# A change to a kernel

A Trainium2 kernel in Tile. Each change is traced through the code before it is run; then its result is given, and at the end why.

## The inputs

From the reference program:

~~~python
kernel_name = 'mk_xattn_seq_d1_seqx_r4_088bf2'
_drawn_inputs = setup_inputs
def setup_inputs(seed: int=0):
    np.random.seed(seed)
    _w = jnp.asarray
    def _rec_inputs():
        import jax
        import jax.numpy as jnp
        _rk = jax.random.key(seed)
        x = -0.000719 + 1.001 * jax.random.normal(jax.random.fold_in(_rk, 1), (8, 112, 320), jnp.float32)
        _lenS = 112 - jax.random.randint(jax.random.fold_in(_rk, 7), (8,), 0, max(1, 112 // 4) + 1, jnp.int32)
        _lenS2 = 375 - jax.random.randint(jax.random.fold_in(_rk, 8), (8,), 0, max(1, 375 // 4) + 1, jnp.int32)
        _ctx_2048P = jax.random.normal(jax.random.fold_in(_rk, 11), (8, 16, 512), jnp.float32)
        _ctx_2048c = jax.random.dirichlet(jax.random.fold_in(_rk, 511), 0.3 * jnp.ones((16,), jnp.float32), (8, 375))
        _ctx_2048t = jnp.einsum('bsk,bkd->bsd', _ctx_2048c, _ctx_2048P)
        _ctx_2048t = _ctx_2048t * jax.lax.rsqrt(jnp.mean(jnp.square(_ctx_2048t)) + 1e-12) * 0.953939
        ctx_2048 = 0.00257118 + 0.99863 * (_ctx_2048t + 0.3 * jax.random.normal(jax.random.fold_in(_rk, 611), (8, 375, 512), jnp.float32))
        fside_S_0 = jax.random.uniform(jax.random.fold_in(_rk, 12), (112,), jnp.float32, 0.0, 0.999706)
        return (x, ctx_2048, fside_S_0)
    x, ctx_2048, fside_S_0 = _rec_inputs()
    def _L0_xattn_setup():
        import jax, jax.numpy as jnp
        import numpy as np
        HEADS = 20
        NUM_TOKENS = 4
        IP_SCALE = 1.0
        SEM_SCALE = 0.5
        RESCALE = 1.0
        EPS = 1e-12
        def _l2norm(x, axis=-1):
            n = jnp.sqrt(jnp.sum(x * x, axis=axis, keepdims=True))
            return x / jnp.maximum(n, EPS)
        key = jax.random.key(seed)
        ks = jax.random.split(key, 10)
        B, S, C = (2, 256, 320)
        T, E = (81, 512)
        inp = {'hidden_states': jax.random.normal(ks[0], (B, S, C), jnp.float32), 'encoder_hidden_states': jax.random.normal(ks[1], (B, T, E), jnp.float32), 'spatial_mask': jax.random.uniform(ks[2], (S,), jnp.float32), 'W_q': jax.random.normal(ks[3], (C, C), jnp.float32) * C ** (-0.5), 'W_k': jax.random.normal(ks[4], (E, C), jnp.float32) * E ** (-0.5), 'W_v': jax.random.normal(ks[5], (E, C), jnp.float32) * E ** (-0.5), 'W_k_ip': jax.random.normal(ks[6], (E, C), jnp.float32) * E ** (-0.5), 'W_v_ip': jax.random.normal(ks[7], (E, C), jnp.float32) * E ** (-0.5), 'W_out': jax.random.normal(ks[8], (C, C), jnp.float32) * C ** (-0.5), 'b_out': jnp.zeros((C,), jnp.float32)}
        return inp
    _L0_xattn_all = _L0_xattn_setup()
    _L0_xattn_in = {k: v for k, v in _L0_xattn_all.items() if k in ('W_q', 'W_k', 'W_v', 'W_k_ip', 'W_v_ip', 'W_out', 'b_out')}
    del _L0_xattn_all
    return {'x': x, 'ctx_2048': ctx_2048, 'fside_S_0': fside_S_0, 'L0_xattn_W_q': _L0_xattn_in['W_q'], 'L0_xattn_W_k': _L0_xattn_in['W_k'], 'L0_xattn_W_v': _L0_xattn_in['W_v'], 'L0_xattn_W_k_ip': _L0_xattn_in['W_k_ip'], 'L0_xattn_W_v_ip': _L0_xattn_in['W_v_ip'], 'L0_xattn_W_out': _L0_xattn_in['W_out'], 'L0_xattn_b_out': _L0_xattn_in['b_out']}
def setup_inputs(seed=0):
    import zlib
    import numpy as np
    out = dict(_drawn_inputs(seed))
    spreads = {'L0_xattn_b_out': (0.0, 0.1)}
    factors = {}
    for name, (base, spread) in spreads.items():
        noise = np.random.default_rng([zlib.crc32(name.encode()), seed]).standard_normal(out[name].shape)
        drawn = base * np.exp(spread * noise) if base else spread * noise
        out[name] = jnp.asarray(drawn.astype(out[name].dtype))
    for name, factor in factors.items():
        out[name] = (out[name] * factor).astype(out[name].dtype)
    return out
~~~

## The kernel

This version passes the check below. Parts that the changes do not touch are left out, as marked.

~~~python
from contextlib import ExitStack
import concourse.bass as bass
import concourse.tile as tile
from concourse import mybir
from concourse.masks import make_identity
from concourse._compat import with_exitstack
F32 = mybir.dt.float32
AF = mybir.ActivationFunctionType
ALU = mybir.AluOpType
AX = mybir.AxisListType
HEADS = 20
NIP = 4
SEM_SCALE = 0.5
EPS = 1e-12
@with_exitstack
def kernel_body(
    ctx: ExitStack,
    tc: tile.TileContext,
    x: bass.AP,
    ehs: bass.AP,
    smask: bass.AP,
    w_q: bass.AP,
# ... lines 23 to 29 left out
):
    nc = tc.nc
    P = 128
    B, S, C = x.shape
    T, E = ehs.shape[1:]
    H = HEADS
    D = C // H
    TT = T - NIP
    NT = (T + P - 1) // P
    TP = NT * P
    NE = E // P
    HC = P // D
    NC = (C + P - 1) // P
    CP = NC * P
    FULL = C // P
    REST = C - FULL * P
    RG = 32
    HN = H * NIP
    VW = NIP + 1 + D
    UW = TT + VW
    UV = UW - D
    SCALE = D ** -0.5
    N = B * NIP
    LEAD = 2
    GROUP = 4
    NG = H // GROUP
    BLK = TP // RG
    QN = P // RG
    WC = [UW - c * P for c in range(NT)]
    GCOL = [sum(WC[:c]) for c in range(NT + 1)]
    GW = GCOL[NT]
    UCOL = QN * GW
    assert (H, D, NC, NT, P) == (20, 16, 3, 3, 128) and RG == 2 * D
    groups = [[i * HC + 2 * a + r for a in range(GROUP)] for i in range(2) for r in range(2)]
    groups.append([2 * HC + a for a in range(GROUP)])
    const = ctx.enter_context(tc.tile_pool(name="const", bufs=1))
    io = ctx.enter_context(tc.tile_pool(name="io", bufs=2))
    work = ctx.enter_context(tc.tile_pool(name="work", bufs=2))
    small = ctx.enter_context(tc.tile_pool(name="small", bufs=3))
    dram = ctx.enter_context(tc.tile_pool(name="dram", bufs=2, space=bass.MemoryType.DRAM))
    ps_qd = ctx.enter_context(tc.tile_pool(name="ps_qd", bufs=4, space=bass.MemoryType.PSUM))
    ps_sc = ctx.enter_context(tc.tile_pool(name="ps_sc", bufs=2, space=bass.MemoryType.PSUM))
    ps_mm = ctx.enter_context(tc.tile_pool(name="ps_mm", bufs=2, space=bass.MemoryType.PSUM))
    turn = []
    pools = {"mm": ps_mm, "sc": ps_sc, "qd": ps_qd}
    def bank(name, spare=False):
        tag = turn.pop(0) if turn else "sc" if spare else "mm"
        return pools[tag].tile([P, 512], F32, tag=tag, name=name)
    engines = {mybir.EngineType.PE, mybir.EngineType.SP, mybir.EngineType.DVE}
    ctx.enter_context(tc.manual_schedule(engines=engines))
    prologue = ctx.enter_context(ExitStack())
    prologue.enter_context(tc.manual_schedule())
    x_sb = const.tile([S, B, C], F32, tag="x_sb", name="x_sb")
    wq_sb = const.tile([P, NC, CP], F32, tag="wq_sb", name="wq_sb")
    wk_sb = const.tile([P, NE, CP], F32, tag="wk_sb", name="wk_sb")
    wv_sb = const.tile([P, NE, C + REST], F32, tag="wv_sb", name="wv_sb")
    wip = work.tile([P, UCOL], F32, tag="u", name="wip")
    wkip_sb = wip[:, : NE * CP].rearrange("p (e f) -> p e f", f=CP)
    wvip_sb = wip[:, NE * CP : NE * (CP + C)].rearrange("p (e f) -> p e f", f=C)
    wo_sb = const.tile([P, NC, C], F32, tag="wo_sb", name="wo_sb")
    ip_sb = const.tile([N, E], F32, tag="ip_sb", name="ip_sb")
    sm_sb = const.tile([S, 1], F32, tag="sm_sb", name="sm_sb")
    bias_sb = const.tile([S, C], F32, tag="bias_sb", name="bias_sb")
    def load_channels(eng, t, w):
        eng.dma_start(t[:, :FULL, :C], w[: FULL * P, :].rearrange("(i p) f -> p i f", p=P))
        eng.dma_start(t[:REST, FULL, :C], w[FULL * P :, :])
    def load_embed(eng, t, w):
        eng.dma_start(t[:, :, :C], w.rearrange("(p e) f -> p e f", e=NE))
    def spread(eng, t):
        v = t[:, :, FULL * P :].rearrange("p k (a r d) -> p k a r d", r=2, d=D)
        for a in (3, 2, 1):
            eng.tensor_copy(v[:, :, a, 0, :], v[:, :, a // 2, a % 2, :])
        eng.memset(v[:, :, :, 1, :], 0.0)
    def chunk(t, e):
        return t.rearrange("t (p e) -> t e p", e=NE)[:, e, :]
    def load_ctx(b):
        ct = io.tile([P, NT, E], F32, tag="ct", name=f"ct_{b}")
        if b >= LEAD:
            v = ct.rearrange("p c e -> p (c e)").rearrange("p (j f) -> p j f", f=P)
            full = TT // RG
            nc.gpsimd.memset(v[:, full, :], 0.0)
            for a in range(QN):
                nc.sync.dma_start(
                    v[a * RG : (a + 1) * RG, :full, :],
                    ehs[b, : full * RG, a * P : (a + 1) * P].rearrange("(j i) f -> i j f", i=RG),
                )
            for a in range(QN):
                nc.sync.dma_start(
                    v[a * RG : a * RG + TT - full * RG, full, :],
                    ehs[b, full * RG : TT, a * P : (a + 1) * P],
                )
            return v
        for c in range(NT):
            rows = min(P, T - c * P)
            some = rows - rows % 16
            nc.sync.dma_start(ct[:some, c, :], ehs[b, c * P : c * P + some, :])
            if some < rows:
                nc.sync.dma_start(ct[some:rows, c, :], ehs[b, c * P + some : c * P + rows, :])
        return ct
    loaded = {0: load_ctx(0)}
    nc.scalar.dma_start(ip_sb, ehs[:, TT:, :])
    wv_in = work.tile([P, BLK, P], F32, tag="xgT", name="wv_in")
    wv_in = wv_in.rearrange("p j k -> p (j k)")[:, : NE * C].rearrange("p (e f) -> p e f", f=C)
    load_embed(nc.sync, wv_in, w_v)
    nc.sync.dma_start(x_sb[:, 0, :], x[0])
    load_channels(nc.sync, wq_sb, w_q)
    load_embed(nc.sync, wk_sb, w_k)
    loaded[1] = load_ctx(1)
    ident = const.tile([P, P], F32, tag="ident", name="ident")
    make_identity(nc, ident)
    nc.gpsimd.memset(wq_sb[REST:, FULL, :], 0.0)
    half = const.tile([P, P], F32, tag="half", name="half")
    nc.gpsimd.memset(half, 1.0)
    for q in range(QN):
        nc.gpsimd.memset(half[q * RG : (q + 1) * RG, q * RG : (q + 1) * RG], 0.5)
    hmask = const.tile([P, HC], F32, tag="hmask", name="hmask")
    nc.vector.tensor_reduce(
        hmask, ident.rearrange("p (h d) -> p h d", d=D), AX.X, ALU.add
    )
    nc.vector.tensor_scalar_mul(hmask, hmask, SCALE)
    emask = const.tile([P, 2], F32, tag="emask", name="emask")
    nc.vector.tensor_reduce(
        emask, hmask.rearrange("p (g r) -> p r g", r=2), AX.X, ALU.add
    )
    ug = const.tile([P, GCOL[NT]], F32, tag="ug", name="ug")
    for c in range(NT):
        nc.gpsimd.memset(ug[:, GCOL[c + 1] - D - 1 : GCOL[c + 1] - D], 1.0)
        nc.gpsimd.memset(ug[:, GCOL[c + 1] - D : GCOL[c + 1]], 0.0)
    NX = 2
    x_ring = []
    for i in range(NX):
        xt = const.tile([P, QN, TP], F32, tag=f"xg_{i}", name=f"xg_{i}")
        nc.gpsimd.memset(xt, 0.0)
        x_ring.append(xt)
    attn_ring = []
    for i in range(2):
        attn_ring.append(const.tile([S, CP], F32, tag=f"attn_{i}", name=f"attn_{i}"))
    k3 = const.tile([P, NT, GROUP, 2, D], F32, tag="k3", name="k3")
    def more_constants():
        nc.gpsimd.memset(k3[:, :, :, 1, :], 0.0)
        nc.gpsimd.memset(wo_sb[REST:, FULL, :], 0.0)
        for at in attn_ring:
            nc.gpsimd.memset(at[:, C:], 0.0)
    ipT = const.tile([P, NE, N], F32, tag="ipT", name="ipT")
    ipnT = const.tile([P, NE, N], F32, tag="ipnT", name="ipnT")
    kip = const.tile([P, NC, N], F32, tag="kip", name="kip")
    kipb = const.tile([P, NC, HC, NIP], F32, tag="kipb", name="kipb")
    vipd = dram.tile([N, C], F32, tag="vipd", name="vipd", bufs=1)
    vipx = dram.tile([2, H, NIP, C], F32, tag="vipx", name="vipx", bufs=1)
    def order_values():
        wv_by = wv_sb[:, :, :C].rearrange("p e (a g d) -> p e a g d", g=NG, d=D)
        for i in range(FULL):
            nc.vector.tensor_copy(
                wv_by[:, :, :, 2 * i : 2 * i + 2, :],
                wv_in[:, :, i * P : (i + 1) * P].rearrange("p e (a r d) -> p e a r d", r=2, d=D),
            )
        nc.vector.tensor_copy(
            wv_by[:, :, :, 2 * FULL, :],
            wv_in[:, :, FULL * P :].rearrange("p e (a d) -> p e a d", d=D),
        )
    def normalised_prompts():
        sq = work.tile([N, E], F32, tag="ipn", name="ipsq", bufs=1)
        ss = small.tile([N, 1], F32, tag="ipss", name="ipss", bufs=1)
        nc.vector.tensor_tensor_reduce(
            out=sq, in0=ip_sb, in1=ip_sb, scale=1.0, scalar=0.0, op0=ALU.mult, op1=ALU.add,
            accum_out=ss,
        )
        nc.vector.tensor_scalar_max(ss, ss, EPS * EPS)
        rn = small.tile([N, 1], F32, tag="iprn", name="iprn", bufs=1)
        nc.scalar.activation(rn, ss, AF.Sqrt)
        nc.vector.reciprocal(rn, rn)
        ipn = work.tile([N, E], F32, tag="ipn", name="ipn", bufs=1)
        nc.vector.tensor_scalar(ipn, ip_sb, rn, 0.5, op0=ALU.mult, op1=ALU.mult)
        yield
        for src, dst, n in ((ipn, ipnT, "n"), (ip_sb, ipT, "r")):
            ps = bank(f"ps_ipT{n}")
            for e in range(NE):
                nc.tensor.transpose(
                    ps[:, e * N : (e + 1) * N], chunk(src, e), ident[:N, :N]
                )
# ... lines 210 to 213 left out
    def prompt_projections():
        spread(nc.gpsimd, wkip_sb)
        for i in range(NC):
            ps = bank(f"ps_kip{i}")
            for e in range(NE):
                nc.tensor.matmul(
                    ps[:, :N],
                    wkip_sb[:, e, i * P : (i + 1) * P],
# ... lines 222 to 226 left out
            nc.vector.tensor_tensor(
                kipb[:, i],
                kip[:, i, :NIP].unsqueeze(1).to_broadcast([P, HC, NIP]),
                hmask.unsqueeze(2).to_broadcast([P, HC, NIP]),
                ALU.mult,
            )
            yield
        ps = bank("ps_vip")
        for e in range(NE):
            nc.tensor.matmul(
                ps[:N, :C], ipT[:, e, :], wvip_sb[:, e, :], start=(e == 0), stop=(e == NE - 1)
            )
        vip = work.tile([N, C], F32, tag="vip", name="vip", bufs=1)
# ... lines 240 to 243 left out
    queries = {}
    pairs = [[0]] + [list(range(b, min(b + 2, B))) for b in range(1, B, 2)]
    def project_queries(bs):
        n = len(bs)
        xT = work.tile([P, NC, 2 * S], F32, tag="xT", name=f"xT_{bs[0]}", bufs=1)
        qm = work.tile([P, NC, 2, 2 * S], F32, tag="qm", name=f"qm_{bs[0]}", bufs=2)
        qT = const.tile([P, NC, S], F32, tag="qT", name="qT") if bs[0] == 0 else None
        for j, b in enumerate(bs):
            queries[b] = (qT, qm, j)
        nc.gpsimd.memset(xT[REST:, FULL, :], 0.0)
        for i in range(NC):
            cn = min(P, C - i * P)
            if bs[0] == 0:
                ps = ps_qd.tile([P, 512], F32, tag="qd", name=f"ps_x_0_{i}")
            else:
                ps = bank(f"ps_x_{bs[0]}_{i}", spare=bs[0] > 1 and i > 0)
            for j, b in enumerate(bs):
                nc.tensor.transpose(
                    ps[:cn, j * S : (j + 1) * S], x_sb[:, b, i * P : i * P + cn], ident[:S, :S]
                )
            nc.scalar.copy(xT[:cn, i, : n * S], ps[:cn, : n * S])
            yield
        for i in range(NC):
            ps = bank(f"ps_q_{bs[0]}_{i}")
            for j in range(NC):
                nc.tensor.matmul(
                    ps[:, : n * S],
                    wq_sb[:, j, i * P : (i + 1) * P],
# ... lines 272 to 274 left out
                )
            for r in range(2 if i < FULL else 1):
                nc.vector.tensor_scalar_mul(
                    qm[:, i, r, : n * S], ps[:, : n * S], emask[:, r : r + 1]
# ... lines 279 to 282 left out
    st = {}
    def load_next(b):
        if 2 <= b < B:
            loaded[b] = load_ctx(b)
    def begin(b):
        s = st[b] = dict(ct=loaded.pop(b))
        s["ctxT"] = work.tile([P, NE, TP], F32, tag="ctxT", name=f"ctxT_{b}")
        if b < LEAD:
            nc.gpsimd.memset(s["ctxT"][:, :, T:], 0.0)
        s["kT"] = work.tile([P, NC, T], F32, tag="kT", name=f"kT_{b}")
        s["k3"] = k3
        s["vd"] = dram.tile([TP, C], F32, tag="vd", name=f"vd_{b}")
        s["u"] = work.tile([P, UCOL], F32, tag="u", name=f"u_{b}")
        s["vr"] = work.tile([P, BLK, NG, D], F32, tag="vr", name=f"vr_{b}")
        s["ipl"] = work.tile([S, H, NIP], F32, tag="ipl", name=f"ipl_{b}")
        s["ss"] = work.tile([S, H], F32, tag="ss", name=f"ss_{b}")
        s["pvs"] = work.tile([S, H, VW], F32, tag="pvs", name=f"pvs_{b}")
        s["vip"] = work.tile([S, NIP, H, D], F32, tag="vipb", name=f"vip_{b}")
    def region(b, c):
        u = st[b]["u"].rearrange("p (q w) -> p q w", w=GW)
        return u[:, :, GCOL[c] : GCOL[c + 1]]
    def prompts_behind(b):
        nc.gpsimd.tensor_copy(
            st[b]["ctxT"][:, :, TT:T], ipnT[:, :, b * NIP : (b + 1) * NIP]
        )
    def transposed_context(b):
        begin(b)
        s = st[b]
        ct, ctxT = s["ct"], s["ctxT"]
        if b >= LEAD:
            for c in range(NT):
                some = slice(c * QN, (c + 1) * QN)
                nc.vector.transpose(
                    ctxT[:, :, c * P : (c + 1) * P].rearrange("p e (j i) -> p j e i", i=RG),
                    ct[:, some, :].rearrange("p j (k e) -> p j e k", e=NE),
                )
                if c == NT - 1:
                    prompts_behind(b)
                yield
            return
        for c in range(NT):
            rows = min(P, TT - c * P)
            ps = bank(f"ps_c_{b}_{c}")
            for e in range(NE):
                nc.tensor.transpose(
                    ps[:, e * P : e * P + rows],
                    chunk(ct[:, c, :], e)[:rows],
                    ident[:rows, :rows],
                )
            o = ctxT[:, :, c * P : c * P + rows]
            i = ps.rearrange("p (e t) -> p e t", t=P)[:, :, :rows]
            if c % 2 and b < 1:
                nc.vector.tensor_copy(o, i)
            else:
                nc.scalar.copy(o, i)
            yield
    def awake(n, end=False):
        ps = bank(f"ps_w_{n}", spare=not end)
        for _ in range(n):
            nc.tensor.matmul(ps[:, :P], ident, ident, start=True, stop=True)
    def first_gram():
        ctxT = st[0]["ctxT"]
        banks = []
        for c in range(NT):
            banks.append(ps_qd.tile([P, 512], F32, tag="qd", name=f"ps_g_0_{c}"))
            if c == NT - 1:
                nc.gpsimd.tensor_copy(ctxT[:, :, TT:T], ipnT[:, :, :NIP])
            c0, c1 = c * P, min(c * P + P, T)
            for r in range(c + 1):
                for e in range(NE):
                    nc.tensor.matmul(
                        banks[r][:, c0 - r * P : c1 - r * P],
                        ctxT[:, e, r * P : (r + 1) * P],
                        ctxT[:, e, c0:c1],
                        start=(e == 0),
                        stop=(e == NE - 1),
                    )
                if c == NT - 1:
                    doubled(banks[r], r)
                yield
    def doubled(ps, c):
        t0 = c * P
        k = min(P, TT - t0)
        g = ug[:, GCOL[c] : GCOL[c] + T - t0]
        nc.scalar.mul(g, ps[:, : T - t0], 2.0)
        nc.gpsimd.tensor_tensor(g[:, :k], g[:, :k], half[:, :k], ALU.mult)
    def gram(b):
        ctxT = st[b]["ctxT"]
        for c in range(NT):
            t0 = c * P
            ps = bank(f"ps_g_{b}_{c}")
            for e in range(NE):
                nc.tensor.matmul(
                    ps[:, : T - t0],
                    ctxT[:, e, t0 : t0 + P],
                    ctxT[:, e, t0:T],
                    start=(e == 0),
                    stop=(e == NE - 1),
                )
            doubled(ps, c)
            yield
    def gram_to_groups(b, blocks):
        for q in blocks:
            for a in range(GROUP):
                nc.sync.dma_start(
                    st[b]["u"][a * RG : (a + 1) * RG, q * GW : (q + 1) * GW],
                    ug[q * RG : (q + 1) * RG, :],
                )
    def keys(b):
        s = st[b]
        if b > 0:
            nc.gpsimd.tensor_copy(s["kT"][:, :, TT:], kip[:, :, b * NIP : (b + 1) * NIP])
        for i in range(NC):
            ps = bank(f"ps_k_{b}_{i}", spare=0 < b < B - 1 and i == FULL)
            if 0 < b < B - 1 and i == FULL:
                for c in range(NT):
                    rows = min(P, TT - c * P)
                    nc.tensor.transpose(
                        ps[:, c * P : c * P + rows],
                        s["k3"][:rows, c].rearrange("p a r d -> p (a r d)"),
                        ident[:rows, :rows],
                    )
                nc.scalar.copy(s["kT"][:, i, :TT], ps[:, :TT])
                yield
                return
            for e in range(NE):
                nc.tensor.matmul(
                    ps[:, :TT],
                    wk_sb[:, e, i * P : (i + 1) * P],
                    s["ctxT"][:, e, :TT],
                    start=(e == 0),
                    stop=(e == NE - 1),
# ... lines 415 to 417 left out
    def last_keys(b, ps):
        s = st[b]
        for e in range(NE):
            if e == NE // 2:
                yield
            nc.tensor.matmul(
                ps[:, :TT],
                wk_sb[:, e, FULL * P :],
                s["ctxT"][:, e, :TT],
                start=(e == 0),
                stop=(e == NE - 1),
# ... lines 429 to 431 left out
    def values(b):
        s = st[b]
        s["vext"] = work.tile([P, NT, C + REST], F32, tag="vext", name=f"vext_{b}", bufs=1)
        ctxT, vext = s["ctxT"], s["vext"]
        w = C + REST if 0 < b < B - 1 else C
        for c in range(NT):
            ps = bank(f"ps_v_{b}_{c}")
            for e in range(NE):
                nc.tensor.matmul(
                    ps[:, :w],
                    ctxT[:, e, c * P : (c + 1) * P],
                    wv_sb[:, e, :w],
                    start=(e == 0),
                    stop=(e == NE - 1),
                )
            nc.scalar.copy(vext[:, c, :w], ps[:, :w])
            if w > C and c == NT - 1:
                nc.gpsimd.tensor_copy(
                    s["k3"][:, :, :, 0, :],
                    vext[:, :, C:].rearrange("p c (a d) -> p c a d", d=D),
                )
            yield
    def values_to_dram(b, eng, c0=0, c1=NT):
        eng.dma_start(
            st[b]["vd"][c0 * P : c1 * P].rearrange("(c p) x -> p c x", p=P),
            st[b]["vext"][:, c0:c1, :C],
        )
    def values_to_groups(b):
        s = st[b]
        w = NG * D
        for a in range(GROUP):
            nc.sync.dma_start(
                s["vr"][a * RG : (a + 1) * RG].rearrange("p j g d -> p j (g d)"),
                s["vd"][:, a * w : (a + 1) * w].rearrange("(j i) x -> i j x", i=RG),
            )
    def prompt_values(b):
        nc.sync.dma_start(
            st[b]["vip"].rearrange("p n h d -> p (n h d)"),
            vipd[b * NIP : (b + 1) * NIP, :].rearrange("n c -> (n c)").partition_broadcast(S),
        )
    def prompt_values_by_head():
        nc.sync.dma_start(
            vipx,
            vipd[N - 2 * NIP :, :]
            .rearrange("(b n) c -> b n c", n=NIP)
            .unsqueeze(1)
            .to_broadcast([2, H, NIP, C]),
        )
    def load_prompt_values_by_head():
        t = io.tile([P, NT, E], F32, tag="ct", name="bd")
        st[B - 1]["xb"] = t[:S, 2, :C]
        bd = t[:HN, :2, :CP]
        nc.sync.dma_start(bd[:, :, :C], vipx.rearrange("b h n c -> (h n) b c"))
        return bd
    def own_channels(bd):
        nc.gpsimd.memset(bd[:, :, C:], 0.0)
        v = bd[:, :, :C].rearrange("p b (h d) -> p b h d", d=D)
        for sign, base in ((1, 0), (-1, NIP - 1)):
            nc.gpsimd.affine_select(
                out=v,
                in_=v,
# ... lines 493 to 497 left out
            )
    def placed(b, g, chunks=range(NT)):
        s = st[b]
        for c in chunks:
            nc.gpsimd.tensor_copy(
                region(b, c)[:, :, UV - c * P :], s["vr"][:, c * QN : (c + 1) * QN, g, :]
            )
    def prompt_logits(b):
        s = st[b]
        qT = queries[b][0]
        ps = bank(f"ps_ip_{b}")
        for i in range(NC):
            heads = slice(0, HC, 1) if i < FULL else slice(0, HC, 2)
            hn = min(HC, H - i * HC)
            nc.tensor.matmul(
                ps[:S, i * HC * NIP : (i * HC + hn) * NIP],
                qT[:, i, :],
# ... lines 515 to 520 left out
    def scores(b, g, a, early=False, ps=None):
# ... lines 522 to 524 left out
        if early and (g + a // 2) % 2:
            ps = ps_qd.tile([P, 512], F32, tag="qd", name=f"ps_s_{b}_{g}_{a}")
        elif ps is None:
            ps = ps_sc.tile([P, 512], F32, tag="sc", name=f"ps_s_{b}_{g}_{a}")
        w = T if b > 0 else TT
        nc.tensor.matmul(
            ps[:S, :w],
            qm[a * RG : (a + 1) * RG, i, r, j * S : (j + 1) * S],
            s["kT"][a * RG : (a + 1) * RG, i, :w],
            start=True,
            stop=True,
        )
        s["sc", g, a] = ps
    def probabilities(b, g, a):
        s = st[b]
        ps = s.pop(("sc", g, a))
        nmx = small.tile([S, 1], F32, tag="nmx", name=f"nmx_{b}_{g}_{a}", bufs=4)
        nc.vector.tensor_reduce(nmx, ps[:S, :TT], AX.X, ALU.max, negate=True)
        if ("p", g) not in s:
            s["p", g] = work.tile([S, GROUP, TT], F32, tag="p", name=f"p_{b}_{g}", bufs=4)
# ... lines 545 to 548 left out
        xg = x_ring[(b * NG + g) % NX]
        rows = xg[a * RG : a * RG + S // QN, :, :TT]
        if (b, g, a) == (B - 1, NG - 1, 1):
            s["third"] = rows, p
            return
        nc.sync.dma_start(rows, p)
        if "third" in s:
            nc.scalar.dma_start(*s.pop("third"))
    def transposed(b, g, j0=0, j1=BLK):
        xg = x_ring[(b * NG + g) % NX]
        if j1 < j0 + 1:
            return
        if ("xT", g) not in st[b]:
            st[b]["xT", g] = work.tile([P, BLK, P], F32, tag="xgT", name=f"xgT_{b}_{g}")
        xT = st[b]["xT", g]
        n = BLK // (2 if b == B - 1 or (b, g) == (0, 0) or j1 - j0 < BLK else 1)
        for j in range(j0, j1, n):
            nc.vector.transpose(
                xT[:, j : j + n].rearrange("p j (k q) -> p q j k", q=QN),
                xg[:, :, j * RG : (j + n) * RG].rearrange("p q (j k) -> p q j k", k=RG),
            )
    def product(b, g, j, heads):
        s = st[b]
        xT = s["xT", g]
        banks = s["qd", g]
        c, q = j // QN, j % QN
        for a in heads:
            nc.tensor.matmul(
                banks[a][:S, j * RG : UW],
                xT[a * RG : (a + 1) * RG, j, :S],
                region(b, c)[a * RG : (a + 1) * RG, q, q * RG :],
                start=(j == 0),
                stop=(j == BLK - 1),
            )
    def products_in(b, g, tags):
        st[b]["qd", g] = [
            pools[tag].tile([P, 512], F32, tag=tag, name=f"ps_qd_{b}_{g}_{a}")
            for a, tag in enumerate(tags)
        ]
    def multiplied(b, g):
        turned_round = b == B - 1 and g % 2 and g < NG - 1
        products_in(b, g, ("mm", "mm", "sc", "sc") if turned_round else ("qd",) * GROUP)
        for j in range(BLK):
            product(b, g, j, range(GROUP))
            yield
        del st[b]["xT", g]
    def value_sums(b, g, a0=0):
        s = st[b]
        for h, ps in list(zip(groups[g], s["qd", g]))[a0:]:
            nc.scalar.copy(s["pvs"][:, h, :], ps[:S, TT:UW])
    def shared(b, g, n):
        s = st[b]
        some = list(enumerate(zip(groups[g], s["qd", g])))[:n]
        if b == B - 1:
            t = work.tile([P, NE, TP], F32, tag="ctxT", name=f"shared_{b}_{g}")
            prods = [t[:S, a, :TT] for a, _ in some]
        else:
            t = work.tile([S, NIP, H, D], F32, tag="wv", name=f"shared_{b}_{g}", bufs=1)
# ... lines 607 to 609 left out
        for a, (h, ps) in some:
# ... lines 611 to 614 left out
        for a, _ in some:
            nc.gpsimd.tensor_tensor(prods[a], prods[a], p[:, a, :], ALU.mult)
        yield
        for a, (h, _) in some:
            nc.scalar.activation(prods[a], prods[a], AF.Copy, accum_out=s["ss"][:, h : h + 1])
        yield
    def reduced(b, g, a0=0, a1=GROUP):
        s = st[b]
        for a, (h, ps) in list(enumerate(zip(groups[g], s["qd", g])))[a0:a1]:
            junk = small.tile([S, TT], F32, tag="junk", name=f"junk_{b}_{h}", bufs=1)
            nc.vector.tensor_tensor_reduce(
# ... lines 626 to 629 left out
                scalar=0.0,
                op0=ALU.mult,
                op1=ALU.add,
                accum_out=s["ss"][:, h : h + 1],
# ... lines 634 to 636 left out
    def with_bias(b):
        nc.gpsimd.tensor_tensor(st[b]["xb"], x_sb[:, b, :], bias_sb, ALU.add)
    def finish(b, heads=(0, H), bd=None):
        s = st[b]
        eng = nc.gpsimd
        h0, h1 = heads
        n = h1 - h0
        part = slice(h0, h1)
        def sm(name):
            return small.tile([S, H], F32, tag=name, name=f"{name}_{b}_{h0}", bufs=1)[:, :n]
        def sm4(name):
            return small.tile([S, H, NIP], F32, tag=name, name=f"{name}_{b}_{h0}", bufs=1)[:, :n]
        def over_ip(t):
            return t.unsqueeze(2).to_broadcast([S, n, NIP])
        pvs = s["pvs"][:, part]
        if "xb" not in s:
            s["xb"] = work.tile([S, C], F32, tag="xb", name=f"xb_{b}", bufs=1)
            with_bias(b)
        z = pvs[:, :, NIP]
        z2 = sm("z2")
        nc.vector.scalar_tensor_tensor(z2, z, EPS * EPS, z, ALU.mult, ALU.mult)
        rn = sm("rn")
        nc.vector.tensor_tensor(rn, s["ss"][:, part], z2, ALU.max)
# ... lines 660 to 662 left out
        def divided():
            eng.tensor_tensor(
                ah, pvs[:, :, NIP + 1 :], zr.unsqueeze(2).to_broadcast([S, n, D]), ALU.mult
            )
        if bd is not None:
# ... lines 668 to 677 left out
        fu = sm4("fu")
        nc.vector.tensor_tensor(fu, pvs[:, :, :NIP], over_ip(rn), ALU.mult)
        nc.vector.scalar_tensor_tensor(fu, fu, SEM_SCALE, s["ipl"][:, part], ALU.mult, ALU.add)
        mx = sm("mx")
        nc.vector.tensor_reduce(mx, fu, AX.X, ALU.max)
# ... lines 683 to 691 left out
        w = sm4("w")
        nc.vector.scalar_tensor_tensor(w, ex, sm_sb, over_ip(rx), ALU.mult, ALU.mult)
        yield
        i0, i1 = h0 * D // P, -(-h1 * D // P)
        if bd is not None:
            ps = bank(f"ps_wT_{b}")
            nc.tensor.transpose(
                ps[: n * NIP, :S], w.rearrange("s h n -> s (h n)"), ident[:S, :S]
            )
            wT = work.tile([P, NE, TP], F32, tag="ctxT", name=f"wT_{b}")[:, 0, :S]
# ... lines 702 to 704 left out
            for i in range(i0, i1):
                o = ps[:, i * S : (i + 1) * S]
                nc.tensor.matmul(
                    o, attn[:, i * P : (i + 1) * P], ident[:S, :S], start=True, stop=False
                )
                nc.tensor.matmul(
                    o,
                    bd[: n * NIP, i * P : (i + 1) * P],
# ... lines 713 to 717 left out
            aT = work.tile([P, NC, S], F32, tag="aT", name=f"aT_{b}_{h0}")
# ... lines 719 to 723 left out
            for i in range(i0, i1):
                nc.tensor.matmul(
                    s["o"][:S, :C], aT[:, i, :], wo_sb[:, i, :], start=(i == 0), stop=(i == NC - 1)
                )
            if h1 < H:
                yield
                return
            yield
        else:
            yield from prompt_sums_and_projection(b, s, eng, part, n, h0, i0, i1, w, attn, ah)
        ob = work.tile([S, C], F32, tag="ob", name=f"ob_{b}", bufs=1)
        nc.vector.tensor_tensor(ob, s["o"][:S, :C], s["xb"], ALU.add)
# ... lines 736 to 739 left out
    def prompt_sums_and_projection(b, s, eng, part, n, h0, i0, i1, w, attn, ah):
        wv = work.tile([S, NIP, H, D], F32, tag="wv", name=f"wv_{b}_{h0}", bufs=1)[:, :, :n]
        eng.tensor_tensor(
            wv,
            s["vip"][:, :, part],
            w.rearrange("p h n -> p n h").unsqueeze(3).to_broadcast([S, NIP, n, D]),
            ALU.mult,
        )
        eng.tensor_tensor(wv[:, :2], wv[:, :2], wv[:, 2:], ALU.add)
        eng.tensor_tensor(ah, ah, wv[:, 0], ALU.add)
        eng.tensor_tensor(ah, ah, wv[:, 1], ALU.add)
        yield
        ps = bank(f"ps_a_{b}_{h0}", spare=True)
        for i in range(i0, i1):
            nc.tensor.transpose(
                ps[:, i * S : (i + 1) * S], attn[:, i * P : (i + 1) * P], ident[:S, :S]
            )
        aT = work.tile([P, NC, S], F32, tag="aT", name=f"aT_{b}_{h0}")
# ... lines 758 to 762 left out
        ps = s["o"]
        for i in range(i0, i1):
            nc.tensor.matmul(
                ps[:S, :C], aT[:, i, :], wo_sb[:, i, :], start=(i == 0), stop=(i == NC - 1)
            )
        yield
    def projected_prompts(bd):
        k0 = FULL * HC * NIP
        k = HN - k0
        ps = bank("ps_bT", spare=True)
        nc.tensor.matmul(
            ps[:REST, :k],
            bd[k0:HN, FULL * P : C],
# ... lines 776 to 779 left out
        bT = work.tile([P, NC, S], F32, tag="aT", name="bT")
        nc.scalar.copy(bT[:REST, 0, :k], ps[:REST, :k])
        yield
        ps = bank("ps_bw", spare=True)
        nc.tensor.matmul(
            ps[:k, :C], bT[:REST, 0, :k], wo_sb[:REST, FULL, :], start=True, stop=True
        )
        bw = work.tile([S, NIP, H, D], F32, tag="wv", name="bw", bufs=1)
# ... lines 788 to 791 left out
    def last_heads(b):
        s = st[b]
        h0, n = FULL * HC, GROUP
        part = slice(h0, H)
        def sm(name, *shape):
            return small.tile([S, n, *shape], F32, tag=f"{name}l", name=f"{name}_last", bufs=1)
        def over_ip(t):
            return t.unsqueeze(2).to_broadcast([S, n, NIP])
        pvs = s["pvs"][:, part]
        z = pvs[:, :, NIP]
        z2, rn, zr = sm("z2"), sm("rn"), sm("zr")
        nc.vector.scalar_tensor_tensor(z2, z, EPS * EPS, z, ALU.mult, ALU.mult)
        nc.vector.tensor_tensor(rn, s["ss"][:, part], z2, ALU.max)
        nc.vector.reciprocal(zr, z)
        attn = attn_ring[b % 2]
        nc.vector.tensor_tensor(
            attn[:, :C].rearrange("p (h d) -> p h d", d=D)[:, part],
            pvs[:, :, NIP + 1 :],
            zr.unsqueeze(2).to_broadcast([S, n, D]),
            ALU.mult,
        )
        nc.scalar.activation(rn, rn, AF.Sqrt)
        nc.scalar.preload_act_table(AF.Exp)
        ps = bank(f"ps_a_{b}_{h0}")
        nc.tensor.transpose(ps[:, :S], attn[:, FULL * P :], ident[:S, :S])
        yield
        nc.vector.reciprocal(rn, rn)
        fu, ex, w = sm("fu", NIP), sm("ex", NIP), sm("w", NIP)
        nc.vector.tensor_tensor(fu, pvs[:, :, :NIP], over_ip(rn), ALU.mult)
        nc.vector.scalar_tensor_tensor(fu, fu, SEM_SCALE, s["ipl"][:, part], ALU.mult, ALU.add)
        mx, sx, rx = sm("mx"), sm("sx"), sm("rx")
        nc.vector.tensor_reduce(mx, fu, AX.X, ALU.max)
# ... lines 824 to 826 left out
        aT = work.tile([P, NC, S], F32, tag="aT", name=f"aT_{b}_{h0}")
        nc.scalar.copy(aT[:, FULL, :], ps[:, :S])
        nc.vector.tensor_reduce(sx, ex, AX.X, ALU.add)
        nc.vector.reciprocal(rx, sx)
        nc.vector.scalar_tensor_tensor(w, ex, sm_sb, over_ip(rx), ALU.mult, ALU.mult)
        yield
        k = n * NIP
        ps = bank(f"ps_wT_{b}_{h0}")
        nc.tensor.transpose(ps[:k, :S], w.rearrange("s h n -> s (h n)"), ident[:S, :S])
        wT = small.tile([S, S], F32, tag="wTl", name="wT_last", bufs=1)
        nc.scalar.copy(wT[:k], ps[:k, :S])
        nc.tensor.matmul(
            s["o"][:S, :C], aT[:, FULL, :], wo_sb[:, FULL, :], start=False, stop=False
        )
        nc.tensor.matmul(s["o"][:S, :C], wT[:k], s["bw"], start=False, stop=True)
        yield
        ob = work.tile([S, C], F32, tag="xb", name=f"ob_{b}", bufs=1)
# ... lines 844 to 847 left out
    def drain(*gens):
        for gen in gens:
            for _ in gen:
                pass
    steps = [(b, g) for b in range(B) for g in range(NG)]
    gens = {}
    def run(key, make, pieces=1):
        if key not in gens:
            gens[key] = make()
        for _ in range(pieces):
            next(gens[key], None)
# ... lines 859 to 870 left out
    drain(products)
    gram_to_groups(0, range(QN))
    run(("v", 0), lambda: values(0))
    run(("q", 0), lambda: project_queries(pairs[0]), 3)
    run(("v", 0), None, 2)
    values_to_dram(0, nc.scalar)
    spread(nc.gpsimd, wq_sb)
    nc.gpsimd.tensor_copy(wv_sb[:, :, C:], wk_sb[:, :, FULL * P : C])
    spread(nc.gpsimd, wk_sb)
    run(("q", 0), None)
    run(("k", 0), lambda: keys(0))
# ... lines 882 to 909 left out
    def f(b, pieces=1):
        if b >= 0:
            run(("f", b), lambda: finish(b), pieces)
    def k(b, pieces=1):
        run(("k", b), lambda: keys(b), pieces)
    def v(b, pieces=1):
        run(("v", b), lambda: values(b), pieces)
    def gr(b, pieces=1):
        run(("g", b), lambda: gram(b), pieces)
    def q(b, pieces=1):
        for bs in pairs:
            if bs[0] == b:
                run(("q", b), lambda: project_queries(bs), pieces)
    def turned(b, pieces=1):
        if LEAD <= b < B:
            run(("c", b), lambda: transposed_context(b), pieces)
    LOW, HIGH = (0, 1), (2, 3)
    def coming_scores(n, heads, tag):
        for a in heads:
            ps = pools[tag].tile([P, 512], F32, tag=tag, name=f"ps_s_{n}_{a}")
            scores(*steps[n], a, ps=ps)
    def coming_probabilities(n, heads):
        for a in heads:
            probabilities(*steps[n], a)
    def alone(n):
        for j, _ in enumerate(multiplied(*steps[n])):
            for at, heads, tag in ((0, HIGH, "sc"), (1, LOW, "mm")):
                if j == at:
                    coming_scores(n + LEAD, heads, tag)
                    coming_probabilities(n + LEAD, heads)
    def pair(n):
        one, two = steps[n], steps[n + 1]
        b, g = one
        tags = ("mm", "sc") if b % 2 and g == NG - 1 else ("sc", "mm")
        ends = (BLK - 2, BLK - 1)
        products_in(b, g, ("qd",) * GROUP)
        for j in range(BLK - 2):
# ... lines 947 to 951 left out
            if j == 1:
                transposed(*two, BLK // 2, BLK)
            if j % QN == QN - 1:
                placed(*two, (j // QN,))
        products_in(*two, (tags[1],) * 2 + (tags[0],) * 2)
        for there, here in ((HIGH, LOW), (LOW, HIGH)):
            product(*two, 0, there)
            for j in ends:
                product(b, g, j, here)
        del st[b]["xT", g]
        placed(*two, (NT - 1,))
        moved(b, g)
        if g > 1:
            turned(b + 2)
        if b % 2 and g in (0, NG - 1):
            f(b - 1 - (g == 0))
        if g in (1, 2):
# ... lines 969 to 987 left out
    def moved(b, g):
        nb = b + 1
        if b % 2 == 0:
            if g in (1, 2):
                gram_to_groups(nb, (g - 1,))
            if g == 3:
                gram_to_groups(nb, (3,))
                values_to_groups(nb)
        else:
            if g in (0, 1):
                gram_to_groups(nb, (g,))
            if g == 2:
                gram_to_groups(nb, (3,))
    def behind(n):
        b, g = steps[n]
        nb = b + 1
        two = steps[n + 1 : min(n + 3, len(steps) - NG + 1)]
        def tr(i):
            if i < len(two):
                transposed(*two[i], 0, BLK // (1 + i))
        if b % 2 == 0 and g == 0:
            if n == 0:
                turn[:] = ["sc", "sc", "mm", "qd", "qd", "qd", "qd", "mm"]
            else:
                turn[:] = ["qd"] * 4 + ["mm"]
                k(b)
# ... lines 1014 to 1028 left out
            load_next(b + 2)
        elif b % 2 == 0 and g == 2:
            turn[:] = ["qd"] * 6 + ["mm"]
            gram_to_groups(nb, (2,))
# ... lines 1033 to 1042 left out
        elif b % 2 == 0:
            new = nb < B - 1
            turn[:] = ["qd"] * (3 + (b > 0)) + (["qd", "mm", "mm"] if new else ["mm"])
            turned(b + 2)
            q(nb, 1 + (not new))
# ... lines 1048 to 1111 left out
    before = ("f", b - 1)
    def coming(g, heads):
        for a in heads:
            if g == 1:
                ps = ps_qd.tile([P, 512], F32, tag="qd", name=f"ps_s_{b}_{g + LEAD}_{a}")
            else:
                ps = bank(f"ps_s_{b}_{g + LEAD}_{a}", spare=a > 1)
            scores(b, g + LEAD, a, ps=ps)
            probabilities(b, g + LEAD, a)
    for g in range(NG):
        if g == 1:
            keys3 = last_keys(b, ps_qd.tile([P, 512], F32, tag="qd", name=f"ps_k_{b}_{FULL}"))
# ... lines 1124 to 1188 left out
_INS = [
# ... lines 1190 to 1200 left out
_OUTS = [((8, 112, 320), "float32")]
def kernel(**inputs):
# ... lines 1203 to 1209 left out
    for name in _INS:
        a = _np.ascontiguousarray(inputs[name])
        arrays[f"in_{name}_dram"] = a
        args.append(
            nc.dram_tensor(
# ... lines 1215 to 1217 left out
    for i, (shape, dtype) in enumerate(_OUTS):
        dt = _mybir.dt.from_np(_np.dtype(dtype))
        args.append(nc.dram_tensor(f"out_{i}_dram", shape, dt, kind="ExternalOutput").ap())
# ... lines 1221 to 1226 left out
~~~

## The check

Each version is built for the chip and then run in the instruction-level simulator with its race detector on. The run must end, and the outputs must be finite and agree with the reference within bounds. A version can fail by a data race, a semaphore race, a deadlock, NaN or inf, wrong values, a read of memory that it has not written, or a refusal by the build. The simulator fills memory that was never written with NaN and refuses most reads of bytes that still belong to an earlier tile. Tile gives a tile its slot at its first write; tiles of one tag take their slots in the order in which the code first writes them, while other ready work may be reordered; a deadlock over slots is found when the kernel is built.

## Change 1, to the kernel above

~~~diff
--- before.py
+++ after.py
@@ -60,6 +60,9 @@
     GW = GCOL[NT]
     UCOL = QN * GW
     assert (H, D, NC, NT, P) == (20, 16, 3, 3, 128) and RG == 2 * D
+    DEAL = ((0, 1, 2, 3), (2, 3, 1, 0), (3, 0, 1, 2))
+    def dealt(b, c):
+        return DEAL[c] if b > 0 else DEAL[0]
     groups = [[i * HC + 2 * a + r for a in range(GROUP)] for i in range(2) for r in range(2)]
     groups.append([2 * HC + a for a in range(GROUP)])
     const = ctx.enter_context(tc.tile_pool(name="const", bufs=1))
@@ -138,10 +141,12 @@
     ident = const.tile([P, P], F32, tag="ident", name="ident")
     make_identity(nc, ident)
     nc.gpsimd.memset(wq_sb[REST:, FULL, :], 0.0)
-    half = const.tile([P, P], F32, tag="half", name="half")
-    nc.gpsimd.memset(half, 1.0)
-    for q in range(QN):
-        nc.gpsimd.memset(half[q * RG : (q + 1) * RG, q * RG : (q + 1) * RG], 0.5)
+    half = const.tile([P, NT, P], F32, tag="half", name="half")
+    def halves(c):
+        nc.gpsimd.memset(half[:, c, :], 1.0)
+        for p, q in enumerate(DEAL[c]):
+            nc.gpsimd.memset(half[p * RG : (p + 1) * RG, c, q * RG : (q + 1) * RG], 0.5)
+    halves(0)
     hmask = const.tile([P, HC], F32, tag="hmask", name="hmask")
     nc.vector.tensor_reduce(
         hmask, ident.rearrange("p (h d) -> p h d", d=D), AX.X, ALU.add
@@ -166,6 +171,8 @@
         attn_ring.append(const.tile([S, CP], F32, tag=f"attn_{i}", name=f"attn_{i}"))
     k3 = const.tile([P, NT, GROUP, 2, D], F32, tag="k3", name="k3")
     def more_constants():
+        for c in range(1, NT):
+            halves(c)
         nc.gpsimd.memset(k3[:, :, :, 1, :], 0.0)
         nc.gpsimd.memset(wo_sb[REST:, FULL, :], 0.0)
         for at in attn_ring:
@@ -365,21 +372,27 @@
         k = min(P, TT - t0)
         g = ug[:, GCOL[c] : GCOL[c] + T - t0]
         nc.scalar.mul(g, ps[:, : T - t0], 2.0)
-        nc.gpsimd.tensor_tensor(g[:, :k], g[:, :k], half[:, :k], ALU.mult)
+        nc.gpsimd.tensor_tensor(g[:, :k], g[:, :k], half[:, 0, :k], ALU.mult)
     def gram(b):
         ctxT = st[b]["ctxT"]
         for c in range(NT):
             t0 = c * P
             ps = bank(f"ps_g_{b}_{c}")
             for e in range(NE):
-                nc.tensor.matmul(
-                    ps[:, : T - t0],
-                    ctxT[:, e, t0 : t0 + P],
-                    ctxT[:, e, t0:T],
-                    start=(e == 0),
-                    stop=(e == NE - 1),
-                )
-            doubled(ps, c)
+                for p, q in enumerate(DEAL[c]):
+                    nc.tensor.matmul(
+                        ps[p * RG : (p + 1) * RG, q * RG : T - t0],
+                        ctxT[:, e, t0 + q * RG : t0 + (q + 1) * RG],
+                        ctxT[:, e, t0 + q * RG : T],
+                        start=(e == 0),
+                        stop=(e == NE - 1),
+                    )
+            k = min(P, TT - t0)
+            g = ug[:, GCOL[c] : GCOL[c] + T - t0]
+            for p, q in enumerate(DEAL[c]):
+                here = slice(p * RG, (p + 1) * RG)
+                nc.scalar.mul(g[here, q * RG :], ps[here, q * RG : T - t0], 2.0)
+            nc.gpsimd.tensor_tensor(g[:, :k], g[:, :k], half[:, c, :k], ALU.mult)
             yield
     def gram_to_groups(b, blocks):
         for q in blocks:
@@ -452,10 +465,24 @@
                 )
             yield
     def values_to_dram(b, eng, c0=0, c1=NT):
-        eng.dma_start(
-            st[b]["vd"][c0 * P : c1 * P].rearrange("(c p) x -> p c x", p=P),
-            st[b]["vext"][:, c0:c1, :C],
-        )
+        s = st[b]
+        if b == 0:
+            eng.dma_start(
+                s["vd"][c0 * P : c1 * P].rearrange("(c p) x -> p c x", p=P),
+                s["vext"][:, c0:c1, :C],
+            )
+            return
+        for c in range(c0, c1):
+            q = 0
+            while q < QN:
+                p, n = DEAL[c].index(q), 1
+                while q + n < QN and p + n < QN and DEAL[c][p + n] == q + n:
+                    n += 1
+                to = c * P + p * RG
+                eng.dma_start(
+                    s["vd"][to : to + n * RG], s["vext"][q * RG : (q + n) * RG, c, :C]
+                )
+                q += n
     def values_to_groups(b):
         s = st[b]
         w = NG * D
@@ -572,11 +599,12 @@
         xT = s["xT", g]
         banks = s["qd", g]
         c, q = j // QN, j % QN
+        p = dealt(b, c).index(q)
         for a in heads:
             nc.tensor.matmul(
                 banks[a][:S, j * RG : UW],
                 xT[a * RG : (a + 1) * RG, j, :S],
-                region(b, c)[a * RG : (a + 1) * RG, q, q * RG :],
+                region(b, c)[a * RG : (a + 1) * RG, p, q * RG :],
                 start=(j == 0),
                 stop=(j == BLK - 1),
             )
~~~

### Trace

1. The hunks in order.
- H1: adds `DEAL` (three permutations of 0..3) and `dealt(b, c)`; no memory.
- H2: `half` grows from [128,128] to [128,3,128] fp32 (+1024 B per partition, pool `const`); `halves(0)` at once.
- H3: `more_constants` writes `half[:, 1]` and `half[:, 2]` on GpSimd.
- H4: `doubled` reads `half[:, 0, :k]`. `gram` splits each matmul into four 32-partition outputs in one PSUM bank, evacuates by four ScalarE muls into `ug`, then multiplies `g[:, :k]` by `half[:, c, :k]`.
- H5: `values_to_dram` for b > 0 permutes 32-row blocks of `vext` into `vd`.
- H6: `product` reads `region(b, c)` at block `p` in place of `q`.

2. Constants. T=375, TT=371, NT=3, NE=4, RG=32, QN=4, D=16, VW=21, UW=392, UV=376, WC=[392,264,136], GCOL=[0,392,656,792], GW=792, BLK=12. `T - t0` = 375, 247, 119; `k` = 128, 128, 115.

3. H2/H3: is each plane of `half` written before it is read? Plane 0 equals the old tile, since `DEAL[0]` is the identity. Planes 1 and 2 come from `more_constants`, whose call site is left out; it also zeroes `k3` and `wo_sb`. `first_gram` goes through `doubled` and needs plane 0 only, written in the prologue. The memsets cover partitions p*32..p*32+32 of an SBUF tile, the same starts 0/32/64/96 as before, only with a permuted column block. For c=2, p=0, q=3 the 0.5 block is columns 96..128; `k`=115 uses 96..115 of it. That planes 1 and 2 precede `gram(1)` is not shown by the printed lines; Tile orders the read after the write if the call is traced first.

4. H4 matmul shapes. Stationary `ctxT[:, e, t0+q*32 : t0+(q+1)*32]` is [128,32], so M=32, and the output has 32 partitions starting at p*32. The Trainium skill, "TensorE: Matmul & The Clock Gate", states that a column tile's position is the output's start partition at 0/32/64/96. Widths:
- c=0, p=q=0: output columns 0..375, moving 0..375.
- c=1, p=0, q=2: output 64..247 (183), moving 192..375 (183).
- c=2, p=0, q=3: output 96..119 (23), moving 352..375 (23); stationary 352..384 reaches the last column of TP=384, inside `ctxT`.
Columns 375..384 of `ctxT` are zeroed by `begin` for b<2 and written by the DVE transposes for b≥2; the old full-width stationary 256..384 read them too.

5. Do four interleaved accumulation groups in one bank clear each other's bits? Order per bank: e=0 issues `start=True` for p=0,1,2,3, then e=1..3 accumulate. The Trainium skill, "PSUM — Partial Sum Buffer", states that `first_mm` clears the bank only on the quadrants written and that groups in different quadrants are independent; different column tiles may share a bank, different row tiles may not. All four use K=128, so one row tile, and each p owns one quadrant. The sums survive.

6. ScalarE evacuation: `nc.scalar.mul(g[here, q*RG:], ps[here, q*RG : T-t0], 2.0)` reads exactly the columns the matmul of quadrant p wrote, same partitions in and out. No unwritten PSUM is read. It leaves `g[here, :q*32]` untouched.

7. GpSimd then reads and rewrites all of `g[:, :k]`, including those untouched columns. Were they ever written? `ug` is a single `const` tile, and `first_gram` fills `ug[:, GCOL[c] : GCOL[c]+T-t0]` on all 128 partitions through `doubled`: bank r is written at columns 0..375-128r across c=r..2. So batch 0 leaves finite values there. On later batches the stale columns are multiplied by `half[p, c, :q*32]` = 1.0, the 0.5 block lying at q*32..(q+1)*32, so they neither grow nor turn NaN. `product` skips them, starting at `q * RG`.

8. Meaning of a `u` block. `gram_to_groups` copies `ug[q*32:(q+1)*32, :]`, all 792 columns, into `u` block q. After the change block p holds, in region c, Gram rows of token block c*4+`DEAL[c][p]`. `product` picks `p = dealt(b, c).index(q)`: j=4 (c=1,q=0) gives p=3; j=6 (q=2) gives p=0; j=8 (c=2,q=0) gives p=1; j=11 (q=3) gives p=0. Each matches the quadrant where step 4 put that q. Output width `UW - j*RG` for j=11 is 40, moving `WC[2] - 96` = 40. The ones column and zeros at the end of each region are set on every partition, so they hold under any permutation. For b=0 `dealt` returns the identity, agreeing with `first_gram`. `gram` itself uses `DEAL[c]` without `b`; a printed call with b=0 does not exist.

9. H5 run by hand.
- c=0: q=0, p=0, n=4: `vd[0:128]` from `vext[0:128, 0]`.
- c=1, (2,3,1,0): q=0→p=3, n=1: `vd[224:256]`; q=1→p=2, next entry is 0, n=1: `vd[192:224]`; q=2→p=0, n=2: `vd[128:192]` from `vext[64:128]`.
- c=2, (3,0,1,2): q=0→p=1, n=3: `vd[288:384]` from `vext[0:96]`; q=3→p=0: `vd[256:288]` from `vext[96:128]`.
All 384 rows are written once, ranges disjoint. `values_to_groups` loads `vd` block j=c*4+p into `vr[:, j]`, and `placed` copies it to region c block p, columns from `UV - c*P`. So V of token block q sits in block p beside its Gram rows. Sources are SBUF, destinations DRAM, both legal for DMA; `vd` is a pool tile whose write-to-read order Tile tracks.

10. Does the hand-placed schedule depend on which block is filled when? `moved` and `behind` call `gram_to_groups(nb, (q,))` one block at a time; each copies all three regions, so it must follow the whole of `gram(nb)` just as before, and the yields in `gram` remain one per c. For odd b only blocks 0, 1, 3 are printed in `moved`; the rest of `behind` and `pair` is left out. Block 3 is now first read at j=3 as before (c=0 is the identity), and every block has been read by j=3, so the permutation at j≥4 demands nothing earlier. `placed` fills all four blocks of a region in one copy, unchanged. It writes the last 16 columns, over the zeros that `gram_to_groups` copied there, and that order is untouched.

11. Slots and queues. No new tile or tag, one `bank()` call per c as before, so `turn` pops the same tags. PE gains 36 matmuls per batch, ScalarE 9 muls, the DMA issuer up to 5 transfers; the ScalarE reads follow the last matmul of their quadrant and Tile serialises same-bank pairs of two engines. The SBUF total cannot be formed exactly; growth is 1 KiB per partition.

12. Weighing. No certain fault appears. Possible ones: SBUF overflow by the extra 1 KiB, or a builder objection to fp32 column-tiled matmuls, on which the Trainium skill does not say more than step 4. The riskiest new access is the GpSimd read of `g[:, :k]` over columns `gram` no longer writes; `g = ug[:, GCOL[c] : GCOL[c] + T - t0]` with `nc.scalar.mul(g, ps[:, : T - t0], 2.0)` in `doubled` for batch 0 closes it. The version is expected to pass.

Verdict before the run: it passes the check (chance of passing: 77 in 100).

### Result

The version passed the check. It also gave the right result on a Trainium2 chip.

## Why change 1 passed

A near version read memory that it had not written, or went out of bounds:

~~~text
RuntimeError: Attempt to read data for psum tensor ps_g_1_0_542 (id: 42) accessed memory that's potentially conflicting with
  - ps_w_4_154 (line 80, id: 1)
  - ps_s_2_2_458 (line 952, id: 38)
~~~

From that version to this one:

~~~diff
--- before.py
+++ after.py
@@ -366,12 +366,12 @@
                     )
                 if c == NT - 1:
-                    doubled(banks[r], r, 0)
+                    doubled(banks[r], r)
                 yield
-    def doubled(ps, c, h):
+    def doubled(ps, c):
         t0 = c * P
         k = min(P, TT - t0)
         g = ug[:, GCOL[c] : GCOL[c] + T - t0]
         nc.scalar.mul(g, ps[:, : T - t0], 2.0)
-        nc.gpsimd.tensor_tensor(g[:, :k], g[:, :k], half[:, h, :k], ALU.mult)
+        nc.gpsimd.tensor_tensor(g[:, :k], g[:, :k], half[:, 0, :k], ALU.mult)
     def gram(b):
         ctxT = st[b]["ctxT"]
@@ -388,5 +388,10 @@
                         stop=(e == NE - 1),
                     )
-            doubled(ps, c, c)
+            k = min(P, TT - t0)
+            g = ug[:, GCOL[c] : GCOL[c] + T - t0]
+            for p, q in enumerate(DEAL[c]):
+                here = slice(p * RG, (p + 1) * RG)
+                nc.scalar.mul(g[here, q * RG :], ps[here, q * RG : T - t0], 2.0)
+            nc.gpsimd.tensor_tensor(g[:, :k], g[:, :k], half[:, c, :k], ALU.mult)
             yield
     def gram_to_groups(b, blocks):
~~~

The weakest place is the evacuation of the Gram bank in `gram`. After the split, quadrant p is written only at `ps[p * RG : (p + 1) * RG, q * RG : T - t0]`. For c=0, where p=q, columns 0..32 of quadrant 1, 0..64 of quadrant 2 and 0..96 of quadrant 3 get no write under the new tile.

The line that keeps this right is `nc.scalar.mul(g[here, q * RG :], ps[here, q * RG : T - t0], 2.0)`, which reads exactly the range each matmul wrote.

The near version called `doubled(ps, c, c)`, whose `nc.scalar.mul(g, ps[:, : T - t0], 2.0)` reads columns 0..375 on all 128 partitions. The message names `ps_g_1_0` (b=1, c=0, the first split bank) and two earlier tiles on those bytes, `ps_w_4` and `ps_s_2_2`. The rule comes from the message and the check: the simulator refuses most reads of a tile, this one among them, where its bytes still belong to an earlier tile.

The full-width read stays in the passing version for `first_gram`. There the matmuls write `banks[r][:, c0 - r * P : c1 - r * P]` on all partitions for c=r..2, which covers the range read. Since `product` starts at `q * RG`, the near version's stale columns would likely go unused on a chip; not run.

The trace in hindsight. Step 6 decided it: it matched each ScalarE read to its quadrant's written columns, the range the near version overran. Step 7 closed the matching stale columns in `ug`; steps 8 and 9 confirmed the permutation. Step 12 ranked the `ug` read as riskiest, while the near version's run points to the PSUM read of step 6.

Step 3 rested on the left-out call of `more_constants`, step 10 on left-out parts of `behind` and `pair`. The result settles both, and also the 1024 B of extra SBUF and the build's acceptance of fp32 column-tiled matmuls. The chip run supports step 5 on per-quadrant accumulation.

To carry over. When a matmul is split into per-quadrant outputs that start at different columns, compare the PSUM range each evacuation reads with the range written under that tile, and check that the SBUF columns now skipped were written earlier if a wider instruction still reads them.
